# Graph attention layer with edge-type mask, output projection, residual and layer norm

A Trainium2 kernel in raw Bass, and a series of changes to it. Each change is traced through the code, then its result is given.

Weight tiles pass through a ring of four slots: SP loads them (with ACT's help for the first two), ACT makes a high part, DVE or Pool makes the low part, and PE multiplies the parts into PSUM banks. Edges are turned into mask cells that Pool scatters to DRAM and loads back as `mask`. Eight head pairs then run in a software pipeline of `step` calls: ACT and DVE make the softmax planes, while Pool scales `v2`, and ACT and Pool split each pair's values into the high and low planes of `vp`, which has two parities. PE reads `vp` in `values`, and the result is projected, added to the residual `res` and normalised by rows. Counted semaphores such as `v_scaled`, `vp_hi_done`, `vp_done` and `pv_done` order the engines.

## The inputs

The reference program's inputs, by name, type and shape:

~~~text
x: float32 [384, 1024]
src: int32 [6144]
dst: int32 [6144]
edge_type_5: int32 [6144]
L0_gnn_edge_type_weights: float32 [4]
L0_gnn_wq: float32 [1024, 1024]
L0_gnn_bq: float32 [1024]
L0_gnn_wk: float32 [1024, 1024]
L0_gnn_bk: float32 [1024]
L0_gnn_wv: float32 [1024, 1024]
L0_gnn_bv: float32 [1024]
L0_gnn_wiq: float32 [1024, 1024]
L0_gnn_biq: float32 [1024]
L0_gnn_wik: float32 [1024, 1024]
L0_gnn_bik: float32 [1024]
L0_gnn_wiv: float32 [1024, 1024]
L0_gnn_biv: float32 [1024]
L0_gnn_wo: float32 [1024, 1024]
L0_gnn_bo: float32 [1024]
~~~

## The kernel

This version passes the check below. Parts that the changes do not touch are left out, as marked.

~~~python
from contextlib import ExitStack
import concourse.bass as bass
import numpy as np
from concourse import mybir
F32 = mybir.dt.float32
F32R = mybir.dt.float32r
BF16 = mybir.dt.bfloat16
FP16 = mybir.dt.float16
I32 = mybir.dt.int32
ACT = mybir.ActivationFunctionType
ALU = mybir.AluOpType
AX_X = mybir.AxisListType.X
ds = bass.ds
P = 128
N = 384
NT = N // P
F = 1024
KT = F // P
HEADS = 16
D = F // HEADS
PAIRS = HEADS // 2
HALF = 512
ETYPES = 4
LN_EPS = 1e-5
E = 6144
CHUNKS = E // P
GC = 8
GROUPS = CHUNKS // GC
GE = GC * P
WC = 4
WINDOWS = CHUNKS // WC
BEYOND = float(1 << 18)
RING = 4
L1_TILES = 3 * KT
IV_TILE = L1_TILES
PAIR_TILE = IV_TILE + KT
WO_TILE = PAIR_TILE + 2 * PAIRS
TILES = WO_TILE + KT
LAST_TILES = TILES - RING
SCORE_PLACE = 3
VALUE_PLACE = 3
LEAD = 2
POOL_TILE = PAIR_TILE + LEAD
FIRST_TILES = 2
WARM_UP = 9
START = N + FIRST_TILES * P
HALVES = (slice(0, HALF), slice(HALF, F))
V2_PIECES = [[(2 * n + h, HALVES[h]) for h in range(2)] for n in range(NT)]
OUT_PIECES = [[(6, HALVES[0]), (7, HALVES[1])], [(4, HALVES[0]), (1, HALVES[1])],
              [(3, HALVES[0]), (5, slice(HALF, F - HALF // 2)), (2, slice(F - HALF // 2, F))]]
NEG = -3.0e38
UP = float(1 << 15)
FULL = float(1 << 15)
LEAST = 1e-25
SCALE = 1.0 / 8.0
def gnn_layer(nc, start, x_rows, weights, bias_cols, bias_rows, edge_weights, edge_cols, edge_rows,
              key_rows, mask_cells, out):
    with ExitStack() as ctx:
        def sb(name, shape, dt):
            return ctx.enter_context(nc.sbuf_tensor(name, shape, dt))
        def sem(name):
            return ctx.enter_context(nc.semaphore(name))
# ... lines 63 to 95 left out
        turned_hi, turned_lo = (p.rearrange("p (h b m q) -> p h b m q", h=2, b=NT, m=NT) for p in planes[1:])
        bcol = sb("bcol", [P, L1_TILES + 2 * PAIRS], F32)
        neg_max, row_sum, row_inv = (sb(n, [P, 2 * NT], F32) for n in ("neg_max", "row_sum", "row_inv"))
        downs = sb("downs", [P, NT], F32)
# ... lines 100 to 108 left out
        def w_part(t, s, cols):
            if isinstance(t, int) and t >= LAST_TILES:
                place = slice((t - LAST_TILES) * F + cols.start, (t - LAST_TILES) * F + cols.stop)
                return h_hi_flat[:, place], h_lo_flat[:, place]
            return w_hi[:, s, cols], w_lo[:, s, cols]
        def start_raw(k):
            return shared[:, START * k:START * (k + 1)]
        def x_raw(k):
            return start_raw(k)[:, 0:N]
        def first_raw(k):
            return start_raw(k)[:, N:START].rearrange("p (t c) -> p t c", t=FIRST_TILES)
        def first_part(w, k):
            return w[:, 0:FIRST_TILES, k * P:(k + 1) * P]
# ... lines 122 to 128 left out
        bank = [ctx.enter_context(nc.psum_tensor(f"bank{i}", [P, HALF], F32)) for i in range(8)]
# ... lines 130 to 133 left out
        ROW_TILES = (0, 2, 4, 1, 3, 5)
        att_bank = bank[0]
        def v_pair(a):
            return v2[:, :, ds(a * P, P)]
        def v_part(par, z):
            return vp[:, par, z, :, :]
        raw_loaded = [sem(f"raw_loaded{s}") for s in range(RING)]
        start_loaded = [sem(f"start_loaded{k}") for k in range(KT)]
        small_loaded = sem("small_loaded")
        edges_loaded = sem("edges_loaded")
        scratch_stored = sem("scratch_stored")
        table_made, table_filled = sem("table_made"), sem("table_filled")
        values_ready = sem("values_ready")
        cells_ready, cells_stored = sem("cells_ready"), sem("cells_stored")
        mask_loaded = sem("mask_loaded")
        rows_loaded = sem("rows_loaded")
        res_loaded = sem("res_loaded")
        biv_loaded, bo_loaded = sem("biv_loaded"), sem("bo_loaded")
        x_hi_done, x_lo_done = sem("x_hi_done"), sem("x_lo_done")
        w_hi_done, w_lo_dve, w_lo_pool = sem("w_hi_done"), sem("w_lo_dve"), sem("w_lo_pool")
        left_lo_pool = sem("left_lo_pool")
        first_w_loaded = sem("first_w_loaded")
        first_hi, first_lo = sem("first_hi"), sem("first_lo")
        third_half_loaded, third_half_hi, third_half_lo = (
            sem(n) for n in ("third_half_loaded", "third_half_hi", "third_half_lo"))
        tile_done = sem("tile_done")
        acc_hi, pair_hi = sem("acc_hi"), sem("pair_hi")
        acc_free = sem("acc_free")
        consts = sem("consts")
        consts_dve = sem("consts_dve")
        edge_prep = sem("edge_prep")
        softplus_ln = sem("softplus_ln")
        v2_acc, v2_ready = sem("v2_acc"), sem("v2_ready")
        sizes_made, sums_done, sums_read = sem("sizes_made"), sem("sums_done"), sem("sums_read")
        scales_made, back_made = sem("scales_made"), sem("back_made")
        v_scaled, vp_hi_done, vp_hi_seen, vp_done = (
            sem(n) for n in ("v_scaled", "vp_hi_done", "vp_hi_seen", "vp_done"))
        scores_seen = sem("scores_seen")
        scores_ready, masked, exp_done = (sem(n) for n in ("scores_ready", "masked", "exp_done"))
        pv_done = sem("pv_done")
        inv_ready, plane_hi_done, plane_lo_done = (
            sem(n) for n in ("inv_ready", "plane_hi_done", "plane_lo_done"))
        turned_hi_landed, turned_lo_landed = (
            [sem(f"{n}{h}") for h in range(2)] for n in ("turned_hi_landed", "turned_lo_landed"))
        att_hi_done, att_lo_done = sem("att_hi_done"), sem("att_lo_done")
        res_ready = sem("res_ready")
        y_ready, var_ready, std_ready, rstd_ready, out_act, out_dve = (
            sem(n) for n in ("y_ready", "var_ready", "std_ready", "rstd_ready", "out_act", "out_dve"))
        stored = sem("stored")
        dve_step = sem("dve_step")
        act_step = sem("act_step")
        pool_step = sem("pool_step")
        block = ctx.enter_context(nc.Block())
        @block.sync
        def _(sp):
            def ring_tile(s):
                sp.dma_start(w_raw[:, s, :], weights[s, :, :]).then_inc(raw_loaded[s], 16)
            def load_tile(t, s):
                sp.wait_ge(w_hi_done, t - RING + 1)
                if t - RING >= POOL_TILE:
                    sp.wait_ge(w_lo_pool, t - RING + 1 - POOL_TILE)
                else:
                    sp.wait_ge(w_lo_dve, t - RING + 1)
                sp.dma_start(w_raw[:, s, :], weights[ds(t, 1), :, :].rearrange("a p n -> (a p) n"))\
                  .then_inc(raw_loaded[s], 16)
            def load_rows(g, slot):
                sp.dma_start(keyb[:, slot, :], key_rows[ds(g, 1), :].to_broadcast([P, GE]))\
                  .then_inc(rows_loaded, 16)
            def start_block(k):
                sp.dma_start(start_raw(k), start[k, :, :]).then_inc(start_loaded[k], 16)
            def third_tile(h):
                sp.dma_start(w_raw[:, FIRST_TILES, HALVES[h]], weights[FIRST_TILES, :, HALVES[h]])\
                  .then_inc((third_half_loaded, raw_loaded[FIRST_TILES])[h], 16)
# ... lines 207 to 244 left out
            for t in range(2 * RING, TILES):
# ... lines 246 to 257 left out
                a, odd = divmod(t - PAIR_TILE - 2 * RING, 2)
                if a >= 0 and not odd:
                    for h in range(2):
                        turn(a, h)
            for n in range(NT):
                for h, half in enumerate(HALVES):
                    if n < NT - 1:
                        sp.wait_ge(out_act, 2 * n + h + 1)
                    else:
                        sp.wait_ge((out_dve, out_act)[h], (1, 2 * n + 1)[h])
                    sp.dma_start(out[n * P:(n + 1) * P, half], res[:, n, half]).then_inc(stored, 16)
            sp.wait_ge(stored, 16 * 2 * NT)
        @block.gpsimd
        def _(pool):
            nc.gpsimd.memset(later[:, :], 1.0).then_inc(pool_step, 1)
            nc.gpsimd.memset(ident[:, :], 0.0).then_inc(pool_step, 1)
            pool.wait_ge(pool_step, 2)
            nc.gpsimd.affine_select(out=later[:, :], in_=later[:, :], compare_op=ALU.is_gt, fill=0.0, base=0,
                                    pattern=[[1, WC * P]], channel_multiplier=-1).then_inc(consts, 1)
            nc.gpsimd.affine_select(out=ident[:, :], in_=ident[:, :], compare_op=ALU.not_equal, fill=1.0, base=0,
                                    pattern=[[1, P]], channel_multiplier=-1).then_inc(consts, 1)
            def low_part(t, s):
                pool.wait_ge(w_hi_done, t + 1)
                cols = slice(0, F)
                hi, lo = w_part(t, s, cols)
                nc.gpsimd.tensor_tensor(lo, w_raw[:, s, cols], hi.bitcast(F32), ALU.subtract)\
                    .then_inc(w_lo_pool, 1)
            def low_halves(t, s):
                pool.wait_ge(w_hi_done, t + 1)
                for h, cols in enumerate(HALVES):
                    hi, lo = w_part(t, s, cols)
                    nc.gpsimd.tensor_tensor(lo, w_raw[:, s, cols], hi.bitcast(F32), ALU.subtract)\
                        .then_inc((left_lo_pool, w_lo_pool)[h], 1)
            def scale_values(a):
                for n in range(NT):
                    mine = v2[:, n, ds(a * P, P)]
                    ins = nc.gpsimd.tensor_tensor(mine, mine, v_scale[:, ds(a * P, P)], ALU.mult)
                ins.then_inc(v_scaled, 1)
            def v_low(a, par):
                pool.wait_ge(vp_hi_done, a + 1)
                nc.gpsimd.sem_inc(vp_hi_seen, 1)
                nc.gpsimd.tensor_tensor(v_part(par, 1), v_pair(a), v_part(par, 0), ALU.subtract).then_inc(vp_done, 1)
            pool.wait_ge(table_filled, 16)
            pool.wait_ge(values_ready, 1)
            for w in range(WINDOWS):
                if w % (GC // WC) == 0:
                    pool.wait_ge(cells_ready, w // (GC // WC) + 1)
                if w:
                    pool.wait_ge(cells_stored, 16 * WC * w)
                for c in range(WC * w, WC * (w + 1)):
                    nc.gpsimd.indirect_dma_start(
                        out=mask_cells, out_offset=bass.IndirectOffsetOnAxis(ap=cell[:, c:c + 1], axis=0),
                        in_=cell_value[:, c:c + 1], in_offset=None, bounds_check=N * N - 1, oob_is_err=False)\
                        .then_inc(cells_stored, 16)
            pool.wait_ge(cells_stored, 16 * CHUNKS)
            pool.dma_start(mask[:, :, :], mask_cells.rearrange("(t p n) a -> p t (n a)", t=NT, p=P))\
                .then_inc(mask_loaded, 16)
            def step(j, par):
                t = PAIR_TILE + 2 * j
                s0 = (2 * par + LEAD) % RING
                last = isinstance(j, int) and j == PAIRS - 1
                low_part(t + LEAD, s0)
                if isinstance(j, int) and j == 0:
                    pool.wait_ge(res_loaded, 16)
                    pool.wait_ge(bo_loaded, 16)
                    for n in range(NT):
                        nc.gpsimd.tensor_tensor(res[:, n, :], res[:, n, :], bo_row, ALU.add).then_inc(res_ready, 1)
                elif isinstance(j, int) and j == 1:
                    pool.wait_ge(scales_made, 1)
                    scale_values(0)
                    scale_values(1)
                else:
                    v_low(j - 1, 1 - par)
                if not (isinstance(j, int) and j < 1):
                    pool.wait_ge(plane_lo_done, 2 * NT * j)
                if last:
                    low_halves(t + LEAD + 1, s0 + 1)
                else:
                    low_part(t + LEAD + 1, s0 + 1)
                if not last and not (isinstance(j, int) and j < 1):
                    scale_values(j + 1)
            step(0, 0)
            step(1, 1)
            v_low(0, 0)
            with pool.Fori(1, PAIRS // 2 - 1) as jj:
                step(2 * jj, 0)
                step(2 * jj + 1, 1)
            step(PAIRS - 2, 0)
            step(PAIRS - 1, 1)
            low_part(WO_TILE + 2, 2)
            v_low(PAIRS - 1, 1)
            pool.wait_ge(plane_lo_done, 2 * NT * PAIRS)
            low_part(WO_TILE + 3, 3)
            for i in range(RING):
                low_part(LAST_TILES + i, i)
        @block.scalar
        def _(act):
            act.dma_start(x_raw(0), start[0, :, 0:N]).then_inc(start_loaded[0], 16)
            for k in (2, 4):
                act.dma_start(start_raw(k), start[k, :, :]).then_inc(start_loaded[k], 16)
            act.wait_ge(consts_dve, 1)
            nc.scalar.activation(std[:, 0:1], zeros[:, 0:1], ACT.Copy)
            def high_part(t, s, raws):
                act.wait_ge(raw_loaded[s], 16 * (raws - 1 if s < FIRST_TILES else raws))
                nc.scalar.activation(w_part(t, s, slice(0, F))[0], w_raw[:, s, :], ACT.Copy).then_inc(w_hi_done, 1)
            def split(t, s, raws):
                act.wait_ge(tile_done, t - RING + 1)
                high_part(t, s, raws)
            def start_high(k):
                act.wait_ge(start_loaded[k] if k else first_w_loaded, 16)
                nc.scalar.activation(first_part(w_hi, k), first_raw(k), ACT.Copy)\
                    .then_inc(*((first_hi, 1) if k < KT - 1 else (w_hi_done, FIRST_TILES)))
                act.wait_ge(start_loaded[k], 16)
                nc.scalar.activation(x_hi[:, k, :], x_raw(k), ACT.Copy).then_inc(x_hi_done, 1)
            def third_high(h):
                act.wait_ge((third_half_loaded, raw_loaded[FIRST_TILES])[h], 16)
                nc.scalar.activation(w_hi[:, FIRST_TILES, HALVES[h]], w_raw[:, FIRST_TILES, HALVES[h]], ACT.Copy)\
                    .then_inc((third_half_hi, w_hi_done)[h], 1)
            for k in range(KT):
                start_high(k)
            for h in range(2):
                third_high(h)
            act.wait_ge(small_loaded, 32)
            nc.scalar.activation(ew_abs[:, :], ew[:, :], ACT.Abs).then_inc(act_step, 1)
            act.wait_ge(act_step, 1)
            nc.scalar.activation(ew_exp[:, :], ew_abs[:, :], ACT.Exp, scale=-1.0).then_inc(act_step, 1)
            act.wait_ge(act_step, 2)
            nc.scalar.activation(ew_ln[:, :], ew_exp[:, :], ACT.Ln, bias=1.0).then_inc(softplus_ln, 1)
            def group(g, first=False):
                for s in range(RING):
                    t = RING * g + s
                    if not (first and s == 0):
                        high_part(t + LEAD, (s + LEAD) % RING, g + 1 + (s + LEAD) // RING)
                    act.wait_ge(tile_done, t + 1)
                    nc.scalar.activation(h_hi[:, ds(t, 1), :].rearrange("p a n -> p (a n)"), layer_acc[s][:, 0:N],
                                         ACT.Identity, bias=bcol[:, ds(t, 1)]).then_inc(acc_hi, 1)
            group(0, first=True)
            with act.Fori(1, GROUPS) as g:
                group(g)
            for t in range(IV_TILE, PAIR_TILE):
# ... lines 398 to 400 left out
            def evacuate(t, u, slot, which):
                act.wait_ge(tile_done, t + 1)
                nc.scalar.activation((q_hi, k_hi)[which][:, slot, :], acc[which][:, 0:N],
                                     ACT.Identity, bias=bcol[:, ds(u, 1)]).then_inc(pair_hi, 1)
            def att_high(a):
                act.wait_ge(pv_done, NT * a + NT)
                nc.scalar.activation(att_hi[:, ds(a, 1), :].rearrange("p a n -> p (a n)"), att_bank[:, 0:N],
                                     ACT.Copy, scale=back[:, ds(a, 1)]).then_inc(att_hi_done, 1)
            def size(n):
                act.wait_ge(v2_ready, 2 * n + 2)
                nc.scalar.activation(v_size[n], v2[:, n, :], ACT.Abs).then_inc(sizes_made, 1)
            def v_high(a, par):
                act.wait_ge(v_scaled, a + 1)
                nc.scalar.activation(v_part(par, 0), v_pair(a), ACT.Copy).then_inc(vp_hi_done, 1)
            def exps(a, places):
                for place in places:
                    act.wait_ge(masked, 2 * NT * a + (place + 1))
                    nc.scalar.activation(probs[:, place, :], probs[:, place, :], ACT.Exp,
                                         bias=neg_max[:, place:place + 1], scale=-1.0,
                                         accum_out=row_sum[:, place:place + 1]).then_inc(exp_done, 1)
            def high_planes(a, places):
                for place in places:
                    h, b = divmod(place, NT)
                    if b == 0:
                        if not (isinstance(a, int) and a == 0):
                            act.wait_ge(turned_hi_landed[h], 16 * a)
                        act.wait_ge(inv_ready, 2 * a + (h + 1))
                    nc.scalar.activation(plane_hi[:, h, b, :], probs[:, place, :], ACT.Copy,
                                         scale=row_inv[:, place:place + 1]).then_inc(plane_hi_done, 1)
            def softmax(a, q_tile=None, k_tile=None):
                exps(a, range(0, 4))
                if q_tile is not None:
                    evacuate(*q_tile)
                high_planes(a, (0,))
                exps(a, (4,))
                high_planes(a, (1,))
                exps(a, (5,))
                high_planes(a, range(2, 4))
                if k_tile is not None:
                    evacuate(*k_tile)
                high_planes(a, range(4, 6))
            def step(j, par, first=0):
                t = PAIR_TILE + 2 * j
                a = j - 1
                s0 = (2 * par + LEAD) % RING
                raws = (t + LEAD) // RING + 1 if isinstance(j, int) else first
                attend = not (isinstance(j, int) and j < 1)
                more = not (isinstance(j, int) and j < 2)
                if not attend:
                    size(0)
                if isinstance(j, int) and j == 2:
                    act.wait_ge(back_made, 1)
                    v_high(0, 0)
                split(t + LEAD, s0, raws)
                if not attend:
                    for n in range(1, NT):
                        size(n)
                if more:
                    v_high(a, 1 - par)
                split(t + LEAD + 1, s0 + 1, raws)
                q_tile = (t, L1_TILES + 2 * j, par, 0)
                k_tile = (t + 1, L1_TILES + 1 + 2 * j, par, 1)
                if not attend:
                    evacuate(*q_tile)
                    evacuate(*k_tile)
                elif not more:
                    softmax(a, q_tile, k_tile)
                elif isinstance(j, int) and j == 2:
                    softmax(a, q_tile)
                    evacuate(*k_tile)
                    att_high(j - 2)
                else:
                    softmax(a)
                    evacuate(*q_tile)
                    att_high(j - 2)
                    evacuate(*k_tile)
            for j in range(4):
                step(j, j % 2)
            with act.Fori(2, PAIRS // 2) as jj:
                step(2 * jj, 0, first=jj + (PAIR_TILE + LEAD) // RING + 1)
                step(2 * jj + 1, 1, first=jj + (PAIR_TILE + 2 + LEAD) // RING + 1)
            a = PAIRS - 1
            split(WO_TILE + 2, 2, (WO_TILE + 2) // RING + 1)
            v_high(a, 1)
            split(WO_TILE + 3, 3, (WO_TILE + 3) // RING + 1)
            softmax(a)
            att_high(a - 1)
            act.wait_ge(tile_done, WO_TILE)
            for i in range(RING):
                high_part(LAST_TILES + i, i, LAST_TILES // RING + 1)
            att_high(a)
            for n in range(NT):
                act.wait_ge(var_ready, n + 1)
                nc.scalar.activation(std[:, n:n + 1], mean_var[:, n, 1:2], ACT.Sqrt, bias=LN_EPS)\
                    .then_inc(std_ready, 1)
                act.wait_ge(rstd_ready, n + 1)
                for half in HALVES if n < NT - 1 else HALVES[1:]:
                    nc.scalar.activation(res[:, n, half], res[:, n, half], ACT.Identity, bias=shift[:, n:n + 1],
                                         scale=rstd[:, n:n + 1]).then_inc(out_act, 1)
        @block.vector
        def _(dve):
            steps = [0, 0]
            def then_settle(ins):
                steps[1] += 1
                ins.then_inc(dve_step, 1)
                dve.wait_ge(dve_step, steps[0] + steps[1])
            def new_part(before):
                steps[0], steps[1] = before, 0
# ... lines 509 to 512 left out
            def low_part(t, s):
                dve.wait_ge(w_hi_done, t + 1)
                cols = slice(0, F)
                hi, lo = w_part(t, s, cols)
                nc.vector.tensor_tensor(lo, w_raw[:, s, cols], hi.bitcast(F32), ALU.subtract)\
                    .then_inc(w_lo_dve, 1)
            def start_low(k):
                dve.wait_ge(*((first_hi, k + 1) if k < KT - 1 else (w_hi_done, FIRST_TILES)))
                nc.vector.tensor_tensor(first_part(w_lo, k), first_raw(k), first_part(w_hi, k).bitcast(F32),
                                        ALU.subtract)\
                    .then_inc(*((first_lo, 1) if k < KT - 1 else (w_lo_dve, FIRST_TILES)))
                dve.wait_ge(x_hi_done, k + 1)
                nc.vector.tensor_tensor(x_lo[:, k, :], x_raw(k), x_hi[:, k, :].bitcast(F32),
                                        ALU.subtract).then_inc(x_lo_done, 1)
            def third_low(h):
                dve.wait_ge((third_half_hi, w_hi_done)[h], (1, FIRST_TILES + 1)[h])
                nc.vector.tensor_tensor(w_lo[:, FIRST_TILES, HALVES[h]], w_raw[:, FIRST_TILES, HALVES[h]],
                                        w_hi[:, FIRST_TILES, HALVES[h]].bitcast(F32), ALU.subtract)\
                    .then_inc((third_half_lo, w_lo_dve)[h], 1)
# ... lines 532 to 563 left out
            def count_later(g, slot, chunks):
                for c in chunks:
                    n = P * (WC - c % WC)
                    nc.vector.scalar_tensor_tensor(
                        out=unread[:, c, 0:n],
                        in0=keyb[:, slot, P * c:P * c + n].rearrange("p a e -> p (a e)"),
                        scalar=key[:, ds(GC * g + c, 1)], in1=later[:, 0:n],
                        op0=ALU.is_equal, op1=ALU.mult, accum_out=n_later[:, ds(GC * g + c, 1)]).then_inc(dve_step, 1)
                    steps[1] += 1
            def choose_cells(g):
                mine = ds(GC * g, GC)
                dve.wait_ge(dve_step, steps[0] + steps[1])
                nc.vector.scalar_tensor_tensor(out=cell[:, mine], in0=n_later[:, mine], scalar=BEYOND,
                                               in1=key[:, mine], op0=ALU.mult, op1=ALU.add)\
                    .then_inc(cells_ready, 1)
            def evacuate(t, s):
                dve.wait_ge(acc_hi, t + 1)
                nc.vector.scalar_tensor_tensor(
                    out=h_lo[:, ds(t, 1), :].rearrange("p a n -> p (a n)"), in0=layer_acc[s][:, 0:N],
                    scalar=bcol[:, ds(t, 1)],
                    in1=h_hi[:, ds(t, 1), :].rearrange("p a n -> p (a n)").bitcast(F32),
                    op0=ALU.add, op1=ALU.subtract).then_inc(acc_free, 1)
            dve.wait_ge(small_loaded, 32)
            def group(g, slot):
                t = RING * g
                for s in range(RING):
                    low_part(t + LEAD + s, (LEAD + s) % RING)
                    if s == 0:
                        dve.wait_ge(rows_loaded, 16 * g + 16)
                    count_later(g, slot, range(2 * s, 2 * s + 1))
                    evacuate(t + s, s)
                    count_later(g, slot, range(2 * s + 1, 2 * s + 2))
                choose_cells(g)
# ... lines 597 to 608 left out
            STEPS_PER_GROUP = GC
# ... lines 610 to 614 left out
            def lows(t):
                low_part(t + LEAD, (t + LEAD) % RING)
# ... lines 617 to 619 left out
            for n in range(NT):
                for h in range(2):
                    if 2 * n + h < 5:
                        dve.wait_ge(v2_acc, 2 * n + h + 1)
                    else:
                        dve.wait_ge(tile_done, PAIR_TILE)
                    nc.vector.tensor_tensor(v2[:, n, h * HALF:(h + 1) * HALF], bank[2 * n + h][:, :],
                                            row[:, h * HALF:(h + 1) * HALF], ALU.add).then_inc(v2_ready, 1)
            def evacuate_pair(u, slot, which):
                dve.wait_ge(pair_hi, (u - L1_TILES) + 1)
                nc.vector.scalar_tensor_tensor(
                    out=(q_lo, k_lo)[which][:, slot, :], in0=acc[which][:, 0:N], scalar=bcol[:, ds(u, 1)],
                    in1=(q_hi, k_hi)[which][:, slot, :].bitcast(F32),
                    op0=ALU.add, op1=ALU.subtract).then_inc(acc_free, 1)
            def value_sums():
# ... lines 635 to 641 left out
                nc.vector.tensor_scalar(back[:, :], back[:, :], 1.0 / (FULL * UP), None, ALU.mult)\
                    .then_inc(back_made, 1)
                for h, half in enumerate(HALVES):
                    ins = nc.vector.tensor_scalar(v_scale[:, half], size_bank[h][:, :], LEAST, 1.0 / FULL, ALU.max,
                                                  ALU.mult)
                ins.then_inc(sums_read, 1)
            def value_scales():
                dve.wait_ge(sums_read, 1)
                nc.vector.reciprocal(v_scale[:, :], v_scale[:, :]).then_inc(scales_made, 1)
            def att_low(a):
                dve.wait_ge(att_hi_done, a + 1)
                att = ds(a, 1)
                nc.vector.scalar_tensor_tensor(
                    out=att_lo[:, att, :].rearrange("p a n -> p (a n)"), in0=att_bank[:, 0:N], scalar=back[:, att],
                    in1=att_hi[:, att, :].rearrange("p a n -> p (a n)").bitcast(F32),
                    op0=ALU.mult, op1=ALU.subtract).then_inc(att_lo_done, 1)
            def mask_scores(a, place):
                i = ROW_TILES[place]
                if place == 0 and not (isinstance(a, int) and a == 0):
                    dve.wait_ge(turned_lo_landed[0], 16 * a)
                if place == NT and not (isinstance(a, int) and a == 0):
                    dve.wait_ge(plane_lo_done, 2 * NT * a)
                dve.wait_ge(scores_ready, 2 * NT * a + (i + 1))
                dve.sem_inc(scores_seen, 1)
                nc.vector.tensor_tensor_reduce(out=probs[:, place, :], in0=score_bank[i][:, 0:N],
                                               in1=mask[:, i // 2, :], scale=-SCALE, scalar=3.0e38, op0=ALU.add,
                                               op1=ALU.min, accum_out=neg_max[:, place:place + 1]).then_inc(masked, 1)
            def invert(a, h):
                dve.wait_ge(exp_done, 2 * NT * a + NT * (h + 1))
                cols = slice(NT * h, NT * (h + 1))
                then_settle(nc.vector.tensor_tensor(row_inv[:, cols], row_sum[:, cols], downs[:, :], ALU.mult))
                then_settle(nc.vector.reciprocal(row_inv[:, cols], row_inv[:, cols]))
                dve.sem_inc(inv_ready, 1)
            def low_planes(a, places):
                for place in places:
                    h, b = divmod(place, NT)
                    if b and not h:
                        dve.wait_ge(plane_lo_done, 2 * NT * a + place)
                    if place == NT and not (isinstance(a, int) and a == 0):
                        dve.wait_ge(turned_lo_landed[1], 16 * a)
                    dve.wait_ge(plane_hi_done, 2 * NT * a + (place + 1))
                    nc.vector.scalar_tensor_tensor(out=plane_lo[h][:, b, :], in0=probs[:, place, :],
                                                   scalar=row_inv[:, place:place + 1], in1=plane_hi[:, h, b, :],
                                                   op0=ALU.mult, op1=ALU.subtract).then_inc(plane_lo_done, 1)
            def attention(a, q_tile=None, k_tile=None):
# ... lines 687 to 692 left out
                mask_scores(a, 5)
                if q_tile is not None:
                    evacuate_pair(*q_tile)
                low_planes(a, (0, 1))
                invert(a, 1)
                low_planes(a, range(2, 4))
                if k_tile is not None:
                    evacuate_pair(*k_tile)
                low_planes(a, range(4, 6))
            def step(j, par):
                t = PAIR_TILE + 2 * j
                a = j - 1
                more = not (isinstance(j, int) and j < 2)
                q_tile = (L1_TILES + 2 * j, par, 0)
                k_tile = (L1_TILES + 1 + 2 * j, par, 1)
                if isinstance(j, int) and j < 1:
                    evacuate_pair(*q_tile)
                    value_sums()
                    evacuate_pair(*k_tile)
                    value_scales()
                elif not more:
                    attention(a, q_tile, k_tile)
                elif isinstance(j, int) and j == 2:
                    attention(a, q_tile)
                    evacuate_pair(*k_tile)
                    att_low(j - 2)
                else:
                    attention(a)
                    evacuate_pair(*q_tile)
                    att_low(j - 2)
                    evacuate_pair(*k_tile)
            SOFTMAX_STEPS = 4
            for j in range(4):
                step(j, j % 2)
            before = steps[0] + steps[1]
            with dve.Fori(2, PAIRS // 2) as jj:
                new_part(2 * SOFTMAX_STEPS * jj + (before - 4 * SOFTMAX_STEPS))
                step(2 * jj, 0)
                step(2 * jj + 1, 1)
                assert steps[1] == 2 * SOFTMAX_STEPS
            new_part(before + 2 * SOFTMAX_STEPS * (PAIRS // 2 - 2))
            a = PAIRS - 1
            attention(a)
            for pair in (a - 1, a):
# ... lines 737 to 754 left out
        def _(pe):
            def tile_ready(t, pair_tile=False):
                if pair_tile and not (isinstance(t, int) and t < POOL_TILE):
                    pe.wait_ge(w_lo_pool, t + 1 - POOL_TILE)
                else:
                    pe.wait_ge(w_lo_dve, t + 1)
            def by_outputs(out_ps, s, k, moving_hi, moving_lo):
                cols = slice(k * P, (k + 1) * P)
                pe.matmul(out_ps, w_hi[:, s, cols], moving_hi, start=(k == 0), stop=False)
                pe.matmul(out_ps, w_hi[:, s, cols], moving_lo, start=False, stop=False)
                return pe.matmul(out_ps, w_lo[:, s, cols], moving_hi, start=False, stop=(k == KT - 1))
            def by_nodes(pieces, t, left_hi, left_lo, start, stop):
                last = []
                for i, (left, which) in enumerate(((left_hi, 0), (left_hi, 1), (left_lo, 0))):
                    for b, cols in pieces:
                        ins = pe.matmul(bank[b][:, 0:cols.stop - cols.start], left,
                                        w_part(t, t % RING, cols)[which],
                                        start=(start and i == 0), stop=(stop and i == 2))
                        if i == 2:
                            last.append(ins)
                return last
            pe.wait_ge(consts_dve, 1)
            for i in range(WARM_UP):
                pe.matmul(acc[0][:, 0:P], zeros[:, :], zeros[:, :], start=True, stop=True)
            for k in range(KT):
                cols = slice(k * P, (k + 1) * P)
                def first_products(w, x):
                    for t in range(FIRST_TILES):
                        ins = pe.matmul(layer_acc[t][:, 0:N], w[:, t, cols], x[:, k, :],
                                        start=(k == 0 and w is w_hi and x is x_hi), stop=(k == KT - 1 and x is x_lo))
                        if k == KT - 1 and x is x_lo:
                            ins.then_inc(tile_done, 1)
                pe.wait_ge(*((first_hi, k + 1) if k < KT - 1 else (w_hi_done, FIRST_TILES)))
                pe.wait_ge(x_hi_done, k + 1)
                first_products(w_hi, x_hi)
                pe.wait_ge(*((first_lo, k + 1) if k < KT - 1 else (w_lo_dve, FIRST_TILES)))
                first_products(w_lo, x_hi)
                pe.wait_ge(x_lo_done, k + 1)
                first_products(w_hi, x_lo)
            def group(g, slots=range(RING)):
                for s in slots:
                    t = RING * g + s
                    if isinstance(g, int) and t == FIRST_TILES:
                        pe.wait_ge(third_half_lo, 1)
                    else:
                        tile_ready(t)
                    if not isinstance(g, int):
                        pe.wait_ge(acc_free, t - RING + 3)
                    for k in range(KT):
# ... lines 804 to 810 left out
            for k in range(KT):
# ... lines 812 to 817 left out
                for n in range(NT):
                    cols = slice(n * P, (n + 1) * P)
                    last = by_nodes(V2_PIECES[n], t, h_hi[:, V0 + k, cols], h_lo[:, V0 + k, cols],
                                    k == 0, k == KT - 1)
                    if k == KT - 1:
                        last[0].then_inc(v2_acc, 1)
                        if n < NT - 1:
                            last[1].then_inc(v2_acc, 1)
                last[1].then_inc(tile_done, 1)
            def scores(a, par):
                pe.wait_ge(pair_hi, 2 * a + 2)
# ... lines 829 to 840 left out
            def values(a, par):
                pe.wait_ge(vp_done, a + 1)
                if isinstance(a, int) and a == PAIRS - 1:
                    pe.wait_ge(att_lo_done, a)
                else:
                    pe.wait_ge(masked, 2 * NT * a + 2 * NT + 1)
                def products(turned, z, start=False, stop=False):
                    for m in range(NT):
                        for h in range(2):
                            rows = slice(h * D, (h + 1) * D)
                            ins = pe.matmul(att_bank[rows, 0:N].rearrange("p (b q) -> p b q", b=NT),
                                            vp[:, par, z, m, rows], turned[:, h, :, m, :],
                                            start=(start and m == 0), stop=(stop and m == NT - 1))
                        if stop:
                            ins.then_inc(pv_done, 1)
# ... lines 856 to 862 left out
            def sum_sizes():
                pe.wait_ge(sizes_made, NT)
                for n in range(NT):
                    for b, half in zip(size_bank, HALVES):
                        ins = pe.matmul(b[:, :], ones[:, :], v_size[n][:, half], start=(n == 0), stop=(n == NT - 1))
                ins.then_inc(sums_done, 1)
            def step(j, par):
                start = isinstance(j, int) and j < 1
                more = not (isinstance(j, int) and j < 2)
                a = j - 1
                t = PAIR_TILE + 2 * j
                for which in range(2):
                    tile_ready(t + which, pair_tile=True)
                    pe.wait_ge(acc_free, L1_TILES + 2 * j + (which + 1))
                    for k in range(KT):
                        ins = by_outputs(acc[which][:, 0:N], 2 * par + which, k, h_hi[:, which * KT + k, :],
                                         h_lo[:, which * KT + k, :])
                        if k == KT - 1:
                            ins.then_inc(tile_done, 1)
                        if start:
                            if which == 1 and k == 0:
                                sum_sizes()
                            continue
                        if which == 0 and k == SCORE_PLACE:
                            if not (isinstance(j, int) and j < 3):
                                pe.wait_ge(att_lo_done, j - 2)
                            if isinstance(a, int) and a == 0:
                                pe.wait_ge(v2_ready, 2 * NT)
                                pe.wait_ge(sums_read, 1)
                            scores(a, 1 - par)
                            if more and not (isinstance(j, int) and j < 4):
                                values(j - 2, par)
                        if which == 1 and k == VALUE_PLACE and isinstance(j, int) and j == 2:
                            values(0, par)
                    if which == 0 and isinstance(j, int) and j == 3:
                        values(1, par)
            for j in range(4):
                step(j, j % 2)
            with pe.Fori(2, PAIRS // 2) as jj:
                step(2 * jj, 0)
                step(2 * jj + 1, 1)
            left, right = slice(0, 1), slice(1, 2)
            def project(n, k, pieces=slice(None)):
                if n == 0:
                    if k == 1 and pieces == left:
                        pe.wait_ge(left_lo_pool, 1)
                    else:
                        tile_ready(WO_TILE + k, pair_tile=True)
                    pe.wait_ge(att_lo_done, k + 1)
                cols = slice(n * P, (n + 1) * P)
                return by_nodes(OUT_PIECES[n][pieces], WO_TILE + k, att_hi[:, k, cols], att_lo[:, k, cols],
                                k == 0, k == KT - 1)
            a = PAIRS - 1
            pe.wait_ge(acc_free, L1_TILES + 1 + 2 * PAIRS)
            project(0, 0, left)
            project(0, 1, left)
# ... lines 919 to 925 left out
            for k in range(3):
                project(1, k)
            pe.wait_ge(masked, 2 * NT * PAIRS)
            for k in range(3):
                project(2, k, left)
# ... lines 931 to 939 left out
            for i in range(len(OUT_PIECES[2])):
                for k in range(4 if i == 0 else 0, KT):
                    last = project(2, k, slice(i, i + 1))
                last[0].then_inc(y_ready, 1)
_OUT = (N, F)
def kernel(x, src, dst, edge_type_5, L0_gnn_edge_type_weights, L0_gnn_wq, L0_gnn_bq, L0_gnn_wk, L0_gnn_bk,
# ... lines 946 to 949 left out
    def by_out(w):
        return np.asarray(w).reshape(KT, P, KT, P).transpose(0, 3, 2, 1).reshape(KT, P, F)
    def by_in(w):
        return np.asarray(w).T.reshape(KT, P, F)
# ... lines 954 to 974 left out
    args = [nc.dram_tensor(n, v.shape, mybir.dt.from_np(v.dtype), kind="ExternalInput").ap()
            for n, v in arrays.items()]
    key_rows = nc.dram_tensor("key_rows", (GROUPS, GE), F32, kind="Internal").ap()
    mask_cells = nc.dram_tensor("mask_cells", (N * N, 1), F32, kind="Internal").ap()
    out = nc.dram_tensor("out", _OUT, F32, kind="ExternalOutput").ap()
# ... lines 980 to 983 left out
~~~

## The check

Each version is built for the chip and then run in the instruction-level simulator with its race detector on. The run must end, and the outputs must be finite and agree with the reference within bounds. A version can fail by a data race (a PSUM bank conflict among them), a semaphore race, a deadlock, NaN or inf, wrong values, a read of memory that it has not written, or a refusal by the build. The simulator fills memory that was never written with NaN and refuses most reads of bytes that still belong to an earlier tile.

## Change 1, to the kernel above

~~~diff
--- before.py
+++ after.py
@@ -166,8 +166,7 @@
         v2_acc, v2_ready = sem("v2_acc"), sem("v2_ready")
         sizes_made, sums_done, sums_read = sem("sizes_made"), sem("sums_done"), sem("sums_read")
         scales_made, back_made = sem("scales_made"), sem("back_made")
-        v_scaled, vp_hi_done, vp_hi_seen, vp_done = (
-            sem(n) for n in ("v_scaled", "vp_hi_done", "vp_hi_seen", "vp_done"))
+        v_scaled, vp_hi_done, vp_done = sem("v_scaled"), sem("vp_hi_done"), sem("vp_done")
         scores_seen = sem("scores_seen")
         scores_ready, masked, exp_done = (sem(n) for n in ("scores_ready", "masked", "exp_done"))
         pv_done = sem("pv_done")
@@ -295,7 +294,6 @@
                 ins.then_inc(v_scaled, 1)
             def v_low(a, par):
                 pool.wait_ge(vp_hi_done, a + 1)
-                nc.gpsimd.sem_inc(vp_hi_seen, 1)
                 nc.gpsimd.tensor_tensor(v_part(par, 1), v_pair(a), v_part(par, 0), ALU.subtract).then_inc(vp_done, 1)
             pool.wait_ge(table_filled, 16)
             pool.wait_ge(values_ready, 1)
@@ -315,30 +313,29 @@
             def step(j, par):
                 t = PAIR_TILE + 2 * j
                 s0 = (2 * par + LEAD) % RING
-                last = isinstance(j, int) and j == PAIRS - 1
                 low_part(t + LEAD, s0)
                 if isinstance(j, int) and j == 0:
                     pool.wait_ge(res_loaded, 16)
                     pool.wait_ge(bo_loaded, 16)
                     for n in range(NT):
                         nc.gpsimd.tensor_tensor(res[:, n, :], res[:, n, :], bo_row, ALU.add).then_inc(res_ready, 1)
-                elif isinstance(j, int) and j == 1:
+                if isinstance(j, int) and j == 1:
                     pool.wait_ge(scales_made, 1)
                     scale_values(0)
                     scale_values(1)
-                else:
+                elif not (isinstance(j, int) and j < 1):
+                    if isinstance(j, int) and j == 2:
+                        v_low(0, 0)
                     v_low(j - 1, 1 - par)
+                    scale_values(j)
                 if not (isinstance(j, int) and j < 1):
                     pool.wait_ge(plane_lo_done, 2 * NT * j)
-                if last:
+                if isinstance(j, int) and j == PAIRS - 1:
                     low_halves(t + LEAD + 1, s0 + 1)
                 else:
                     low_part(t + LEAD + 1, s0 + 1)
-                if not last and not (isinstance(j, int) and j < 1):
-                    scale_values(j + 1)
             step(0, 0)
             step(1, 1)
-            v_low(0, 0)
             with pool.Fori(1, PAIRS // 2 - 1) as jj:
                 step(2 * jj, 0)
                 step(2 * jj + 1, 1)
@@ -448,13 +445,13 @@
                 more = not (isinstance(j, int) and j < 2)
                 if not attend:
                     size(0)
-                if isinstance(j, int) and j == 2:
-                    act.wait_ge(back_made, 1)
-                    v_high(0, 0)
                 split(t + LEAD, s0, raws)
                 if not attend:
                     for n in range(1, NT):
                         size(n)
+                if isinstance(j, int) and j == 2:
+                    act.wait_ge(back_made, 1)
+                    v_high(0, 0)
                 if more:
                     v_high(a, 1 - par)
                 split(t + LEAD + 1, s0 + 1, raws)
~~~

The change moves Pool's `v_low(0, 0)` into a `j == 2` branch of `step`, replaces `scale_values(j + 1)` with an earlier `scale_values(j)`, delays ACT's first `v_high` past `split`, and drops `vp_hi_seen`. Two things are to be checked: whether `v_low` runs once for each pair before `values` reads `vp`, and whether every `v_high` gets its `v_scaled` count without a cycle of waits.

Pool calls `step` with 0 and 1, then with `2 * jj` and `2 * jj + 1` under `with pool.Fori(1, PAIRS // 2 - 1) as jj:`, then with 6 and 7. The loop covers pairs 2 to 5 with a loop variable, which is no Python int, so `isinstance(j, int) and j == 2` is false in every Pool call. The new `v_low(0, 0)` is never traced and the old one is deleted; seven calls remain, for pairs 1 to 7.

PE's step 2 runs `values(0, par)`, whose `pe.wait_ge(vp_done, a + 1)` asks for 1. `v_low(1, 1)` supplies it, but writes `v_part(1, 1)`. The plane `v_part(0, 1)` is first written by `v_low(2, 0)`, behind `v_high(2, 0)`, which ACT reaches only after `att_high(0)` has waited for three `pv_done` from pair 0's `values`. That call therefore reads a plane of `vp` that was never written.

The `v_scaled` counts hold: ACT's step j needs count j for `v_high(a, 1 - par)`, and Pool's step j - 1 has supplied it. `vp_done` would also stop at 7, short of pair 7's 8, but pair 0's read comes first.

Verdict: it reads memory that it has not written, or goes out of bounds.

Result: the version read memory that it had not written, or went out of bounds.

~~~text
RuntimeError: Attempt to read data for sbuf tensor vp (id: 14) accessed memory that's uninitialized
~~~

## Change 2, to the kernel above

~~~diff
--- before.py
+++ after.py
@@ -315,30 +315,29 @@
             def step(j, par):
                 t = PAIR_TILE + 2 * j
                 s0 = (2 * par + LEAD) % RING
-                last = isinstance(j, int) and j == PAIRS - 1
                 low_part(t + LEAD, s0)
                 if isinstance(j, int) and j == 0:
                     pool.wait_ge(res_loaded, 16)
                     pool.wait_ge(bo_loaded, 16)
                     for n in range(NT):
                         nc.gpsimd.tensor_tensor(res[:, n, :], res[:, n, :], bo_row, ALU.add).then_inc(res_ready, 1)
-                elif isinstance(j, int) and j == 1:
+                if isinstance(j, int) and j == 1:
                     pool.wait_ge(scales_made, 1)
                     scale_values(0)
                     scale_values(1)
-                else:
+                elif not (isinstance(j, int) and j < 1):
+                    if isinstance(j, int) and j == 2:
+                        v_low(0, 0)
                     v_low(j - 1, 1 - par)
+                    scale_values(j)
                 if not (isinstance(j, int) and j < 1):
                     pool.wait_ge(plane_lo_done, 2 * NT * j)
-                if last:
+                if isinstance(j, int) and j == PAIRS - 1:
                     low_halves(t + LEAD + 1, s0 + 1)
                 else:
                     low_part(t + LEAD + 1, s0 + 1)
-                if not last and not (isinstance(j, int) and j < 1):
-                    scale_values(j + 1)
             step(0, 0)
             step(1, 1)
-            v_low(0, 0)
             with pool.Fori(1, PAIRS // 2 - 1) as jj:
                 step(2 * jj, 0)
                 step(2 * jj + 1, 1)
@@ -455,6 +454,9 @@
                 if not attend:
                     for n in range(1, NT):
                         size(n)
+                if isinstance(j, int) and j == 2:
+                    act.wait_ge(back_made, 1)
+                    v_high(0, 0)
                 if more:
                     v_high(a, 1 - par)
                 split(t + LEAD + 1, s0 + 1, raws)
~~~

The change moves Pool's `v_low(0, 0)` into a `j == 2` branch of `step`, replaces `scale_values(j + 1)` with an earlier `scale_values(j)`, and adds a `v_high(0, 0)` after ACT's first `split` for `j == 2`. Two things are to be checked: whether `vp_hi_done` rises once per pair, as `v_low` counts it, and whether `v_low` runs once for each pair before `values` reads `vp`.

ACT runs `for j in range(4):` with Python ints, so both `j == 2` tests that guard `v_high(0, 0)` are true. Step 2 issues `v_high(0, 0)`, the split of tile 38, `v_high(0, 0)` again, then `v_high(1, 1)`. Both copies for pair 0 write the same 384 elements of each partition in `v_part(0, 0)`. Between them ACT waits for `tile_done` 35 (PE's step 1), `raw_loaded[2]` (a load held by `w_hi_done` 35 and `w_lo_pool` 1, both from step 0), `back_made` 1 and `v_scaled` 1. None of these follows the first copy's `vp_hi_done`, so no wait orders the second write after the first: a data race. The bytes are equal, so the double write alone would spare a chip; the extra count would not, since `v_low(1, 1)` could pass its wait for 2 before `v_high(1, 1)`.

On Pool, j is 0, 1, a loop variable, 6 or 7, so the new `v_low(0, 0)` is never traced and the old one is gone. `values(0, par)` would take `vp_done` 1 from `v_low(1, 1)` and find `v_part(0, 1)` unwritten. That needs `vp_hi_done` 2, which the second copy supplies, so the race is met first.

Verdict: it fails with a data race.

Result: the version failed with a data race.

~~~text
RaceCondition: Single-core race (core 0)
WRITE(vp) without proper synchronization with prior op WRITE(vp) which is Activation instruction #105, but this WRITE is only synchronized with Activation instructions through #99.
Prior Instruction I-882 : ACT Activation wait:S[v_scaled]>=1 out=[dt.float16@vp_set:[[1536, 128], [1, 384]]] in=[dt.float32@shared_set:[[5376, 128], [1024, 3], [1, 128]], 0, 1, 0] func=ActivationFunctionType.Copy  update:S[vp_hi_done]++1
Current Instruction I-888 : ACT Activation wait:S[v_scaled]>=1 out=[dt.float16@vp_set:[[1536, 128], [1, 384]]] in=[dt.float32@shared_set:[[5376, 128], [1024, 3], [1, 128]], 0, 1, 0] func=ActivationFunctionType.Copy  update:S[vp_hi_done]++1
~~~

## Change 3, to the kernel above

~~~diff
--- before.py
+++ after.py
@@ -315,27 +315,27 @@
             def step(j, par):
                 t = PAIR_TILE + 2 * j
                 s0 = (2 * par + LEAD) % RING
-                last = isinstance(j, int) and j == PAIRS - 1
                 low_part(t + LEAD, s0)
                 if isinstance(j, int) and j == 0:
                     pool.wait_ge(res_loaded, 16)
                     pool.wait_ge(bo_loaded, 16)
                     for n in range(NT):
                         nc.gpsimd.tensor_tensor(res[:, n, :], res[:, n, :], bo_row, ALU.add).then_inc(res_ready, 1)
-                elif isinstance(j, int) and j == 1:
+                if isinstance(j, int) and j == 1:
                     pool.wait_ge(scales_made, 1)
                     scale_values(0)
                     scale_values(1)
-                else:
+                elif not (isinstance(j, int) and j < 1):
+                    if isinstance(j, int) and j == 2:
+                        v_low(0, 0)
                     v_low(j - 1, 1 - par)
+                    scale_values(j)
                 if not (isinstance(j, int) and j < 1):
                     pool.wait_ge(plane_lo_done, 2 * NT * j)
-                if last:
+                if isinstance(j, int) and j == PAIRS - 1:
                     low_halves(t + LEAD + 1, s0 + 1)
                 else:
                     low_part(t + LEAD + 1, s0 + 1)
-                if not last and not (isinstance(j, int) and j < 1):
-                    scale_values(j + 1)
             step(0, 0)
             step(1, 1)
             v_low(0, 0)
@@ -448,13 +448,13 @@
                 more = not (isinstance(j, int) and j < 2)
                 if not attend:
                     size(0)
-                if isinstance(j, int) and j == 2:
-                    act.wait_ge(back_made, 1)
-                    v_high(0, 0)
                 split(t + LEAD, s0, raws)
                 if not attend:
                     for n in range(1, NT):
                         size(n)
+                if isinstance(j, int) and j == 2:
+                    act.wait_ge(back_made, 1)
+                    v_high(0, 0)
                 if more:
                     v_high(a, 1 - par)
                 split(t + LEAD + 1, s0 + 1, raws)
~~~

The change adds a `v_low(0, 0)` under `j == 2` in Pool's `step`, replaces `scale_values(j + 1)` with an earlier `scale_values(j)`, and delays ACT's `v_high(0, 0)` past `split`. Two things are to be checked: whether every wait in `split`, `v_high` and `v_low` can be met in the new order, and whether `vp_done` rises once per pair, as `values` counts it.

In ACT's step 2, `split(t + LEAD, s0, raws)` handles tile 38. It waits for `tile_done` 35, given by tile 34 in PE's step 1, and for a load held by `w_hi_done` 35 and `w_lo_pool` 1, both from step 0. `v_high(0, 0)` then needs `back_made` 1 from DVE's step 0 and `v_scaled` 1; `v_high(1, 1)` needs `v_scaled` 2. Pool's step 1 gives both counts ahead of its `v_low(0, 0)`, which waits for `vp_hi_done` 1. From step 2 on, `scale_values(j)` stands behind `v_low(j - 1, 1 - par)`, whose `v_high` needs `v_scaled` j, made in Pool's step j - 1. Every wait points to earlier work, so no circle closes.

Pool's `step` receives the ints 0, 1, 6 and 7 and a loop variable for 2 to 5, so the clause `j == 2` is never traced there and adds no second `v_low(0, 0)`. The call after `step(1, 1)` serves pair 0, steps 2 to 7 serve pairs 1 to 6, and `v_low(PAIRS - 1, 1)` serves pair 7. `vp_done` rises eight times in pair order, which matches `pe.wait_ge(vp_done, a + 1)`.

Verdict: it passes the check.

Result: the version passed the check.

## Change 4, on top of change 3

This one passes the check and is taken as given; later changes start from it.

~~~diff
--- before.py
+++ after.py
@@ -166,8 +166,7 @@
         v2_acc, v2_ready = sem("v2_acc"), sem("v2_ready")
         sizes_made, sums_done, sums_read = sem("sizes_made"), sem("sums_done"), sem("sums_read")
         scales_made, back_made = sem("scales_made"), sem("back_made")
-        v_scaled, vp_hi_done, vp_hi_seen, vp_done = (
-            sem(n) for n in ("v_scaled", "vp_hi_done", "vp_hi_seen", "vp_done"))
+        v_scaled, vp_hi_done, vp_done = sem("v_scaled"), sem("vp_hi_done"), sem("vp_done")
         scores_seen = sem("scores_seen")
         scores_ready, masked, exp_done = (sem(n) for n in ("scores_ready", "masked", "exp_done"))
         pv_done = sem("pv_done")
@@ -295,7 +294,6 @@
                 ins.then_inc(v_scaled, 1)
             def v_low(a, par):
                 pool.wait_ge(vp_hi_done, a + 1)
-                nc.gpsimd.sem_inc(vp_hi_seen, 1)
                 nc.gpsimd.tensor_tensor(v_part(par, 1), v_pair(a), v_part(par, 0), ALU.subtract).then_inc(vp_done, 1)
             pool.wait_ge(table_filled, 16)
             pool.wait_ge(values_ready, 1)
~~~

## Change 5, on top of change 4

~~~diff
--- before.py
+++ after.py
@@ -336,7 +336,6 @@
                     low_part(t + LEAD + 1, s0 + 1)
             step(0, 0)
             step(1, 1)
-            v_low(0, 0)
             with pool.Fori(1, PAIRS // 2 - 1) as jj:
                 step(2 * jj, 0)
                 step(2 * jj + 1, 1)
@@ -446,6 +445,9 @@
                 more = not (isinstance(j, int) and j < 2)
                 if not attend:
                     size(0)
+                if isinstance(j, int) and j == 2:
+                    act.wait_ge(back_made, 1)
+                    v_high(0, 0)
                 split(t + LEAD, s0, raws)
                 if not attend:
                     for n in range(1, NT):
~~~

The change removes Pool's `v_low(0, 0)` after `step(1, 1)` and adds a wait on `back_made` and a `v_high(0, 0)` before ACT's first `split` for `j == 2`. Two things are to be checked: whether the Pool program runs `v_low` for pair 0 before `values` reads `vp`, and whether `vp_hi_done` rises once per pair, as `v_low` counts it.

Pool's `step` receives 0, 1, a loop variable for 2 to 5, then 6 and 7. Its clause `isinstance(j, int) and j == 2` is therefore never traced, and with the call after `step(1, 1)` deleted no `v_low` serves pair 0. `values(0, par)` waits for `vp_done` 1, which `v_low(1, 1)` would supply while `v_part(0, 1)` is still unwritten. This is a fault, but `v_low(1, 1)` first waits for `vp_hi_done` 2.

ACT's `for j in range(4):` passes ints, so both `j == 2` blocks that call `v_high(0, 0)` run in step 2. The order is `v_high(0, 0)`, the split of tile 38, `v_high(0, 0)` again, `v_high(1, 1)`. `vp_hi_done` would reach 9 for eight pairs, and its second count comes from the repeated copy. Both copies write `v_part(0, 0)`. The waits between them are `tile_done` 35 from PE's step 1, `raw_loaded[2]` for a load held by step 0's counts, `back_made` 1 and `v_scaled` 1. None of them follows the first copy's `vp_hi_done`.

No wait thus orders the second write after the first: a data race, met before Pool can pass its wait for 2. Equal bytes would make the double write itself harmless on a chip; the missing low plane would not be.

Verdict: it fails with a data race.

Result: the version failed with a data race.

~~~text
RaceCondition: Single-core race (core 0)
WRITE(vp) without proper synchronization with prior op WRITE(vp) which is Activation instruction #105, but this WRITE is only synchronized with Activation instructions through #99.
Prior Instruction I-877 : ACT Activation wait:S[v_scaled]>=1 out=[dt.float16@vp_set:[[1536, 128], [1, 384]]] in=[dt.float32@shared_set:[[5376, 128], [1024, 3], [1, 128]], 0, 1, 0] func=ActivationFunctionType.Copy  update:S[vp_hi_done]++1
Current Instruction I-883 : ACT Activation wait:S[v_scaled]>=1 out=[dt.float16@vp_set:[[1536, 128], [1, 384]]] in=[dt.float32@shared_set:[[5376, 128], [1024, 3], [1, 128]], 0, 1, 0] func=ActivationFunctionType.Copy  update:S[vp_hi_done]++1
~~~
